# A change to a kernel

A Trainium2 kernel in raw Bass. Each change is traced through the code before it is run; then its result is given, and at the end why.

## The inputs

From the reference program:

~~~python
kernel_name = 'mk_flamingo_gated_d1_seqx_r4_4439c9'
~~~

The reference program's inputs, by name, type and shape:

~~~text
x: float32 [4, 512, 512]
ctx_2048: float32 [4, 512, 512]
g_xattn: float32 [1]
g_ffn: float32 [1]
L0_ffn_Wa: float32 [512, 1536]
L0_ffn_Wp: float32 [512, 512]
L0_ffn_w_std: float32 [16]
L0_ffn_w_rec: float32 [16]
~~~

## The kernel

This version passes the check below. Parts that the changes do not touch are left out, as marked.

~~~python
import concourse.bass as bass
from concourse import mybir
from concourse.alu_op_type import AluOpType as ALU
from contextlib import ExitStack
FP32 = mybir.dt.float32
FP32R = mybir.dt.float32r
BF16 = mybir.dt.bfloat16
U16 = mybir.dt.uint16
U32 = mybir.dt.uint32
ACT = mybir.ActivationFunctionType
AX = mybir.AxisListType
B, T, C = 4, 512, 512
H, D, R = 16, 32, 8
DS = D - R
P = 128
PV_ROWS = 64 + D + 1
NT = T // P
NK = C // P
NF = 3 * C
STEPS = H // 2
SLOTS = 4
SCALE = float(D) ** -0.5
FP8_MAX, ACT_EPS, W_EPS, LN_EPS = 448.0, 1e-4, 1e-6, 1e-5
MAGIC, MIN_NORMAL, EXPONENT_BITS = 1.5 * 2.0 ** 20, 2.0 ** -6, 0x7F80
MAX_UNITS = [[(3, 0)], [(2, 0), (0, 384)], [(1, 0)]]
EXP_UNITS = [[(0, 0)], [(1, 0), (3, 384)], [(2, 0)]]
PROB_COL = [0, 512, 1024, 896]
UNIT_COL = [0, 512, 1024]
UNIT_LEN = [512, 512, 256]
FILL = [
    ["Q2", "K2", "", ""],
    ["Q3", "W0", "", "W1"],
    ["K3", "W2", "", "W3"],
    ["X0", "X1", "", "S0"],
    ["X2 S1", "X3", "", "S2"],
    ["H0 S3", "H1", "", "H2"],
    ["H3", "q0", "", "k0"],
    ["q1", "k1", "", ""],
]
DOWN = {(1, 0): [0], (1, 2): [1], (2, 0): [2], (2, 2): [3], (2, 3): [4], (3, 0): [5], (3, 3): [6], (4, 0): [7]}
DVE_CHAIN, POOL_CHAIN = 43, 11
def pieces(gap, more):
    for name in gap.split():
        if more or name[0] in "VQK":
            yield name[0], int(name[1])
class Chain:
    def __init__(self, eng, sem):
        self.eng, self.sem, self.base, self.n = eng, sem, 0, 0
    def __call__(self, ins, wait=lambda eng, sem, count: eng.wait_ge(sem, count)):
        self.n += 1
        ins.then_inc(self.sem, 1)
        wait(self.eng, self.sem, self.base + self.n)
    def at(self, base):
        self.base, self.n = base, 0
def flamingo_block(nc, x, ctx, g_xattn, g_ffn, wa, wp, w_std, w_rec, out):
    es = ExitStack()
    with es:
        def sb(name, shape, dt=FP32):
            return es.enter_context(nc.sbuf_tensor(name, shape, dt))
        def pb(name, dt=FP32):
            return es.enter_context(nc.psum_tensor(name, [P, 512], dt))
        def sem(name):
            return es.enter_context(nc.semaphore(name))
# ... lines 64 to 79 left out
        def magic(n, k):
            if isinstance(n, int):
                place = (values if k < NT else x_all[:, 1, 2, :])[:, 256 * (k % 2):256 * (k % 2) + 256]
            else:
                place = y[:, k % 2, 256:512]
            return place.bitcast(BF16)
        ident = sb("ident", [P, P])
        ident_bf = sb("ident_bf", [P, P], BF16)
        future = sb("future", [P, P], BF16)
# ... lines 89 to 91 left out
        neg_half = sb("neg_half", [P, NT])
        spare = x_all[:, 1, 0, :]
        swap = spare[:, 256:256 + H * R].bitcast(U32).rearrange("p (h e) -> p h e", h=H)
        half = spare[:, 384:384 + 2 * H].rearrange("p (q h) -> p q h", q=2)
        tails = [x_all[:, 1, 1 + 2 * (i // 2), 256 * (i % 2):256 * (i % 2) + 2 * H * R]
                 .rearrange("p (q h e) -> p q h e", q=2, h=H) for i in range(NK)]
        late_raw = qk_hi[:].bitcast(FP32).rearrange("p g w t -> p (g w t)")[:, 0:NF]
        raw_w = [work[:, 0:NF], work[:, NF:2 * NF], work[:, 2 * NF:3 * NF], late_raw]
        raw_wp = y[:]
        first_x = qk_lo[:].bitcast(FP32).rearrange("p g w t -> p (g w) t")
        w_amax, w_top = sb("w_amax", [P, NT * NK]), sb("w_top", [P, NT * NK])
        w_up, w_down = sb("w_up", [P, NT * NK]), sb("w_down", [P, NT * NK])
        x_amax = sb("x_amax", [P, NT, NK])
        x_up, x_down = sb("x_up", [P, NT, NK]), sb("x_down", [P, NT, NK])
        bn1, mv1 = sb("bn1", [P, NT, 6]), sb("mv1", [P, NT, 2])
        bn2, mv2 = sb("bn2", [P, NT, 6]), sb("mv2", [P, NT, 2])
        rstd1, rstd2 = sb("rstd1", [P, NT]), sb("rstd2", [P, NT])
        row_max = sb("row_max", [P, 8])
        neg_max = sb("neg_max", [8, P], FP32R)
        rden = sb("rden", [P, 8])
        max_bank = [pb("max_bank0"), pb("max_bank1")]
        exp_bank = [pb("exp_bank0"), pb("exp_bank1")]
        pv_bank = pb("pv_bank")
        turn_bank = pb("turn_bank")
        turned_max = exp_bank[0][0:8, 0:P]
        mm_bank = [pb("mm_bank0"), pb("mm_bank1")]
        y_bank = [exp_bank[0], exp_bank[1], turn_bank, exp_bank[1]]
        s_begun = sem("s_begun")
        s_const = sem("s_const")
        s_cleared = sem("s_cleared")
        s_small = sem("s_small")
        s_tanh = sem("s_tanh")
        s_root = sem("s_root")
        s_wload = [sem(f"s_wload{i}") for i in range(NK + 1)]
        s_wscaled = sem("s_wscaled")
# ... lines 127 to 149 left out
        s_sm, s_max = sem("s_sm"), sem("s_max")
        s_mt, s_neg = sem("s_mt"), sem("s_neg")
        s_st, s_exp = sem("s_st"), sem("s_exp")
        s_causal = sem("s_causal")
        s_pv = sem("s_pv")
        s_pvcopy, s_pvt = sem("s_pvcopy"), sem("s_pvt")
        s_norm = sem("s_norm")
        s_yt, s_yhi, s_ylo = sem("s_yt"), sem("s_yhi"), sem("s_ylo")
        s_wpmm = sem("s_wpmm")
        s_outt = sem("s_outt")
# ... lines 160 to 162 left out
        FIRST_OUT = NT
        def wait_apart(eng, sem, count):
            if not isinstance(count, int):
                count = eng.to_reg(count)
                eng.wait_ge(s_begun, 1)
            eng.wait_ge(sem, count)
        def per_batch(eng, body):
            with eng.Fori(0, B - 1) as b:
                body(b, True)
            body(B - 1, False)
        FIRST_TURNS = [(name[0], int(name[1])) for name in "W0 X0 W1 W2 X1 W3 X2 X3 H0 H1 H2 H3".split()]
        def first_bank(p):
            return (turn_bank, exp_bank[0])[p % 2]
        block = es.enter_context(nc.Block())
        @block.sync
        def _(sp):
# ... lines 179 to 181 left out
            def load_tiles(n, parity):
                for i in range(NT):
                    sp.dma_start(x_all[:, parity, i, :], x_v[n, i, :, :]).then_inc(s_xload[i], 16)
            def load_ctx(n):
                for i in range(NT):
                    if isinstance(n, int):
                        src, dst = ctx_v[n, i, :, :], ctx_raw[:, i, :]
                    else:
                        src, dst = ctx_v[bass.ds(n, 1), i, :, :].rearrange("a p c -> p a c"), ctx_raw[:, i:i + 1, :]
                    sp.dma_start(dst, src).then_inc(s_ctxload[i], 16)
# ... lines 192 to 213 left out
            def body(b, more, ctx_more):
                if more:
                    for i in range(NT):
                        if isinstance(b, int):
                            dst, src = x_all[:, (b + 1) % 2, i, :], x_v[b + 1, i, :, :]
                        else:
                            dst = x_all[:, bass.ds((b + 1) % 2, 1), i, :]
                            src = x_v[bass.ds(b + 1, 1), i, :, :].rearrange("a p c -> p a c")
                        sp.dma_start(dst, src).then_inc(s_xload[i], 16)
                for u in range(SLOTS, STEPS):
                    stack(b, u)
                if ctx_more:
                    wait_apart(sp, s_scaled, 8 * b + 8 + NT)
                    load_ctx(b + 2)
                if more:
                    for u in range(SLOTS):
                        stack(b + 1, u)
                for i in range(NT):
                    wait_apart(sp, s_outt, FIRST_OUT + NT * b + i + 1)
                    if not isinstance(b, int):
                        sp.dma_start(out_v[bass.ds(b, 1), i, :, :].rearrange("a p c -> p a c"),
                                     x_all[:, bass.ds(b % 2, 1), i, :]).then_inc(s_store, 16)
                    else:
                        sp.dma_start(out_v[b, i, :, :], x_all[:, b % 2, i, :]).then_inc(s_store, 16)
                wait_apart(sp, s_store, 16 * NT * b + 16 * NT)
# ... lines 239 to 243 left out
        def _(pool):
            chain = Chain(pool, s_pool)
            pool.memset(neg_half[:], -0.5).then_inc(s_begun, 1)
            chain(pool.memset(ident[:], 0.0))
            chain(pool.affine_select(out=ident[:], in_=ident[:], compare_op=ALU.not_equal, fill=1.0,
                                     base=0, pattern=[[-1, P]], channel_multiplier=1))
            pool.tensor_copy(ident_bf[:], ident[:]).then_inc(s_const, 1)
            chain(pool.memset(future[:], 0.0))
            pool.affine_select(out=future[:], in_=future[:], compare_op=ALU.is_ge, fill=-3.0e38,
                               base=0, pattern=[[-1, P]], channel_multiplier=1).then_inc(s_const, 1)
            pool.wait_ge(s_const, 2)
# ... lines 255 to 257 left out
            chain(pool.memset(half, 0.5))
            def top(n):
                wait_apart(pool, s_amax, n + 1)
                pool.partition_all_reduce(w_top[:], w_amax[:], P, bass.bass_isa.ReduceOp.max).then_inc(s_top, 1)
            def inv_std(n, mv, rstd, lo, hi, var_sem, rstd_sem, count):
                wait_apart(pool, var_sem, count)
                chain(pool.tensor_scalar(rstd[:, lo:hi], mv[:, lo:hi, 1], LN_EPS, None, ALU.add))
                pool.tensor_tensor(rstd[:, lo:hi], rstd[:, lo:hi], neg_half[:, lo:hi], ALU.pow).then_inc(rstd_sem, 1)
            def inv_std1(n):
                inv_std(n, mv1, rstd1, 0, NT, s_var1, s_rstd1, n + 1)
            def inv_std2(n, pair):
                inv_std(n, mv2, rstd2, 2 * pair, 2 * pair + 2, s_x1, s_rstd2, NT * n + 2 * pair + 2)
            def blocks(ap):
                return ap.rearrange("p (k c) -> p k c", k=NK)
            def spread(scales):
                return scales.unsqueeze(2).broadcast_to([P, NK, P])
            def scale_up(n, k):
                buf = tile_buf[:, k % 4, :]
                if k < NT:
# ... lines 277 to 282 left out
                pool.tensor_tensor(blocks(buf), blocks(src), spread(up), ALU.mult).then_inc(s_scaled, 1)
            def quantise(n, k):
                buf = tile_buf[:, k % 4, :]
                pool.wait_ge(s_magic, 8 * n + k + 1)
                chain(pool.tensor_tensor(buf, buf, magic(n, k), ALU.add))
                pool.tensor_tensor(buf, buf, magic(n, k), ALU.subtract).then_inc(s_round, 1)
            def zero_future(b, u, j):
                wait_apart(pool, s_exp, 48 * b + 6 * u + 3 * j + 3)
                three = prob[j].rearrange("p (a c) -> p a c", c=256)[:, 0:5:2, 0:P]
                pool.affine_select(out=three, in_=three, compare_op=ALU.is_ge, fill=0.0,
                                   base=0, pattern=[[0, 3], [1, P]], channel_multiplier=-1)
                fourth = prob[j][:, PROB_COL[3]:PROB_COL[3] + P]
                last = pool.affine_select(out=fourth, in_=fourth, compare_op=ALU.is_ge, fill=0.0,
                                          base=0, pattern=[[1, P]], channel_multiplier=-1)
                if j:
                    last.then_inc(s_causal, 1)
# ... lines 299 to 311 left out
            def first_scale_up(i):
                pool.wait_ge(s_xscale, i - 1)
                buf = blocks(first_x[:, i, :])
                pool.tensor_tensor(buf, buf, spread(x_up[:, i, :]), ALU.mult).then_inc(s_scaled, 1)
            def first_round(i):
                buf = first_x[:, i, :]
                pool.wait_ge(s_magic, NT + i - 1)
                chain(pool.tensor_tensor(buf, buf, magic(0, NT + i), ALU.add))
                pool.tensor_tensor(buf, buf, magic(0, NT + i), ALU.subtract).then_inc(s_round, 1)
            inv_std1(0)
            top(0)
            scale_up(0, 0)
            scale_up(0, 1)
            for k in range(NT):
                quantise(0, k)
                if k + 2 < NT:
                    scale_up(0, k + 2)
            first_scale_up(2)
            first_scale_up(3)
            first_round(2)
            first_round(3)
            pool.wait_ge(s_small, 64)
            chain(pool.tensor_scalar(wsr_root[:], wsr[:], 1e-8, None, ALU.max))
            pool.tensor_tensor(wsr_root[:], wsr_root[:], half, ALU.pow).then_inc(s_root, 1)
            weight_lo(0)
            weight_lo(1)
            inv_std2(0, 0)
            weight_lo(2)
            inv_std2(0, 1)
            weight_lo(3)
            pool.wait_ge(s_whi, NK + 1)
            pool.tensor_tensor(wp_lo[:], raw_wp, wp_hi[:].bitcast(FP32), ALU.subtract).then_inc(s_wlo, 1)
            pool.sem_inc(s_scaled, 2)
            pool.sem_inc(s_round, 2)
            first = chain.n
            def body(b, more):
                n = b + 1
                chain.at(first + POOL_CHAIN * b)
                before = {0: [(top, ()), (scale_up, (0,)), (scale_up, (1,))], 4: [(inv_std2, (0,))], 5: [(inv_std2, (1,))]}
                after = {0: [(quantise, (0,)), (scale_up, (2,)), (quantise, (1,)), (inv_std1, ()), (scale_up, (3,))],
                         1: [(quantise, (2,)), (quantise, (3,)), (scale_up, (4,))],
                         2: [(scale_up, (5,)), (quantise, (4,)), (quantise, (5,)), (scale_up, (6,))],
                         3: [(scale_up, (7,)), (quantise, (6,)), (quantise, (7,))]}
                for u in range(STEPS):
                    for f, a in before.get(u, []) if more else []:
                        f(n, *a)
                    zero_future(b, u, 0)
                    zero_future(b, u, 1)
                    for f, a in after.get(u, []) if more else []:
                        f(n, *a)
                if more:
                    assert chain.n == POOL_CHAIN, chain.n
            per_batch(pool, body)
        @block.tensor
        def _(pe):
            def split_product(dst, l_hi, l_lo, r_hi, r_lo, done):
                for k in range(NK):
                    pe.matmul(dst, l_hi(k), r_hi(k), start=(k == 0), stop=False)
                    pe.matmul(dst, l_hi(k), r_lo(k), start=False, stop=False)
                    last = pe.matmul(dst, l_lo(k), r_hi(k), start=False, stop=(k == NK - 1))
                last.then_inc(done, 1)
            def turn(src, done, bank=turn_bank):
                for k in range(NK):
                    last = pe.transpose(bank[:, P * k:P * k + P], src[:, P * k:P * k + P], ident[:])
                last.then_inc(done, 1)
            def rows_of(t, i):
                return lambda k: t[:, k, P * i:P * i + P]
            def cols_of(t, lo, n):
                return lambda k: t[:, k, lo:lo + n]
            def side(kind, i, n, more, first=False):
                if kind in "WX":
                    k = i + (NT if kind == "X" else 0)
                    pe.wait_ge(s_quant, 8 * n + k + 1)
                    if k:
                        pe.wait_ge(s_tlo, 12 * n + k)
                    turn(tile_buf[:, k % 4, :], s_turn)
                elif kind == "H":
                    pe.wait_ge(s_hn, NT * n + i + 1)
                    pe.wait_ge(s_tlo, 12 * n + 8 + i)
                    turn(tile_buf[:, i % 4, :], s_turn)
                elif kind == "S":
                    if i >= 2:
                        pe.wait_ge(s_x1, NT * n + i - 1)
                    elif not first:
                        pe.wait_ge(s_qklo, 8 * n - 1 + i)
                    pe.wait_ge(s_tlo, 2 * NT if first else 12 * n + NT + i + 1)
                    split_product(mm_bank[i % 2][:], rows_of(xt_hi, i), rows_of(xt_lo, i),
                                  cols_of(wt_hi, 0, C), cols_of(wt_lo, 0, C), s_cross)
                elif kind == "V":
                    if i < 2:
                        pe.wait_ge(s_qklo, 1 + i if first else 8 * n + 3 + i)
                    else:
                        pe.wait_ge(s_vcopy, NT * n + i - 1)
                    split_product(mm_bank[i % 2][:], rows_of(xt_hi, i), rows_of(xt_lo, i),
                                  cols_of(w_hi, 2 * C, C), cols_of(w_lo, 2 * C, C), s_v)
                else:
                    w, g = (0 if kind in "qQ" else 1), i
                    if g == 0:
                        pe.wait_ge(s_x1, NT * n + 3 + w)
                    elif g == 2:
                        pe.wait_ge(s_vcopy, NT * n + 3 + w)
                        pe.wait_ge(s_qklo, 8 * n + 3 + w)
                        pe.wait_ge(s_outt, FIRST_OUT + NT * n - 1 + w)
                    else:
                        pe.wait_ge(s_qklo, 8 * n + 2 * g - 1 + w)
                    if g == 0:
                        pe.wait_ge(s_tlo, 12 * n + 12)
                    at = C * w + P * g
                    split_product(mm_bank[w][:], cols_of(w_hi, at, P), cols_of(w_lo, at, P),
                                  cols_of(xt_hi, 0, T), cols_of(xt_lo, 0, T), s_qk)
            def scores_for_max(n, u, j, k, first=False):
                s, unit = u % SLOTS, 3 * j + k
                if unit == 0:
                    pe.wait_ge(s_stack[s], 192 * (2 * n + u // SLOTS + 1))
                if unit >= 2 or not first:
                    pe.wait_ge(s_max, 48 * n + 6 * u + unit - 1)
                bank = max_bank[unit % 2]
                for i, col in MAX_UNITS[k]:
                    width = P * (i + 1)
                    pe.matmul(bank[:, col:col + width], q_stack[0:96, s, j, P * i:P * i + P],
                              k_stack[0:96, s, j, 0:width], start=True, stop=False)
                    last = pe.matmul(bank[:, col + P * i:col + width], ident_bf[:], future[:],
                                     start=False, stop=True)
                last.then_inc(s_sm, 1)
            def transpose_max(n, u):
                pe.wait_ge(s_max, 48 * n + 6 * u + 6)
                pe.transpose(turned_max, row_max[:], ident[:]).then_inc(s_mt, 1)
            def scores_t(b, u, j, k):
                s, unit = u % SLOTS, 3 * j + k
                if unit == 0:
                    pe.wait_ge(s_negrow[s], 16 * (2 * b + u // SLOTS + 1))
                if unit >= 2:
                    pe.wait_ge(s_exp, 48 * b + 6 * u + unit - 1)
                bank = exp_bank[unit % 2]
                for i, col in EXP_UNITS[k]:
                    last = pe.matmul(bank[:, col:col + T - P * i], k_stack[0:97, s, j, P * i:P * i + P],
                                     q_stack[0:97, s, j, P * i:T], start=True, stop=True)
                last.then_inc(s_st, 1)
            def weighted_values(b, u):
                if u == 0:
                    pe.wait_ge(s_vcopy, NT * b + NT)
                else:
                    pe.wait_ge(s_norm, 8 * b + u)
                pe.wait_ge(s_causal, 8 * b + u + 1)
                for m in range(NT):
                    for j in range(2):
                        last = pe.matmul(pv_bank[64 * j:64 * j + D + 1, P * m:T], v_aug[:, m, 2 * u + j, :],
                                         prob[j][:, PROB_COL[m]:PROB_COL[m] + T - P * m],
                                         start=(m == 0), stop=(m == NT - 1))
                last.then_inc(s_pv, 1)
            def turn_values(b, u):
                pe.wait_ge(s_pvcopy, 8 * b + u + 1)
                for i in range(NT):
                    last = pe.transpose(pv_bank[:, P * i:P * i + PV_ROWS], values[0:PV_ROWS, P * i:P * i + P],
                                        ident[0:PV_ROWS, 0:PV_ROWS])
                last.then_inc(s_pvt, 1)
            def turn_y(b, i):
                if i == 0:
                    pe.wait_ge(s_norm, 8 * b + 8)
                if i == 3:
                    pe.wait_ge(s_ylo, NT * b + 2)
                turn(y[:, i, :], s_yt, y_bank[i])
            def out_product(b, i, more):
                if i < 2 and more:
                    pe.wait_ge(s_vcopy, NT * b + NT + 3 + i)
                elif i < 2:
                    pe.wait_ge(s_qklo, 8 * b + 7 + i)
                else:
                    pe.wait_ge(s_outt, FIRST_OUT + NT * b + i - 1)
                pe.wait_ge(s_ylo, NT * b + i + 1)
                split_product(mm_bank[i % 2][:], rows_of(wt_hi, i), rows_of(wt_lo, i),
                              cols_of(wp_hi, 0, C), cols_of(wp_lo, 0, C), s_wpmm)
# ... lines 484 to 495 left out
                        side("S", k, 0, True, first=True)
            pe.wait_ge(s_tlo, 12)
            pe.wait_ge(s_wlo, NK)
            side("q", 0, 0, True)
            side("k", 0, 0, True)
            for i in range(3):
                side("V", i, 0, True, first=True)
            pe.wait_ge(s_const, 3)
            for unit in (0, 1):
                scores_for_max(0, 0, 0, unit, first=True)
            pe.wait_ge(s_vcopy, NT - 1)
            side("q", 1, 0, True)
            for unit in (2, 3):
                scores_for_max(0, 0, unit // 3, unit % 3, first=True)
            side("V", 3, 0, True, first=True)
            for unit in (4, 5):
                scores_for_max(0, 0, 1, unit - 3, first=True)
            transpose_max(0, 0)
            pe.wait_ge(s_vcopy, NT)
            side("k", 1, 0, True)
            pe.wait_ge(s_wlo, NK + 1)
            def body(b, more):
                def fill(u, gap):
                    for kind, i in pieces(FILL[u][gap], more):
                        side(kind, i, b if kind in "VQK" else b + 1, more)
                def max_pair(n, u, pair):
                    for unit in (2 * pair, 2 * pair + 1):
                        scores_for_max(n, u, unit // 3, unit % 3)
                def exp_pair(u, pair):
                    for unit in (2 * pair, 2 * pair + 1):
                        scores_t(b, u, unit // 3, unit % 3)
                for u in range(STEPS):
                    ahead = u + 1 < STEPS
                    if ahead:
                        max_pair(b, u + 1, 0)
                    if u:
                        weighted_values(b, u - 1)
                    exp_pair(u, 0)
                    if ahead:
                        max_pair(b, u + 1, 1)
                    fill(u, 0)
                    if u:
                        turn_values(b, u - 1)
                    exp_pair(u, 1)
                    if ahead:
                        max_pair(b, u + 1, 2)
                    fill(u, 1)
                    exp_pair(u, 2)
                    fill(u, 2)
                    if ahead:
                        pe.wait_ge(s_exp, 48 * b + 6 * u + 5)
                        transpose_max(b, u + 1)
                    fill(u, 3)
                weighted_values(b, STEPS - 1)
                n = b + 1
                if more:
                    side("V", 0, n, more)
                turn_values(b, STEPS - 1)
                if more:
                    side("V", 1, n, more)
                for i in range(3):
                    turn_y(b, i)
                if more:
                    max_pair(n, 0, 0)
                    side("V", 2, n, more)
                    max_pair(n, 0, 1)
                    side("V", 3, n, more)
                    max_pair(n, 0, 2)
                turn_y(b, 3)
                out_product(b, 0, more)
                if more:
                    pe.wait_ge(s_ylo, NT * b + 1)
                    transpose_max(n, 0)
                for i in range(1, NT):
                    out_product(b, i, more)
            per_batch(pe, body)
        @block.scalar
        def _(act):
            act.dma_start(gates[:, 0:1], g_xattn.partition_broadcast(P)).then_inc(s_small, 16)
            act.dma_start(gates[:, 1:2], g_ffn.partition_broadcast(P)).then_inc(s_small, 16)
            act.dma_start(wsr[:, 0, :], w_std.partition_broadcast(P)).then_inc(s_small, 16)
            act.dma_start(wsr[:, 1, :], w_rec.partition_broadcast(P)).then_inc(s_small, 16)
            act.wait_ge(s_small, 64)
            act.activation(gates[:], gates[:], ACT.Tanh).then_inc(s_tanh, 1)
            def turned_hi(k, n):
                act.wait_ge(s_turn, 12 * n + k + 1)
                dst = (wt_hi if k < NT else xt_hi)[:, :, P * (k % 4):P * (k % 4) + P]
                act.activation(dst, turn_bank[:].rearrange("p (k c) -> p k c", k=NK), ACT.Copy).then_inc(s_thi, 1)
            def scale_down(n, k):
                act.wait_ge(s_round, 8 * n + k + 1)
                for j in range(NK):
                    down = w_down[:, NK * k + j:NK * k + j + 1] if k < NT else x_down[:, k - NT, j:j + 1]
                    part = tile_buf[:, k % 4, P * j:P * j + P]
                    last = act.activation(part, part, ACT.Copy, scale=down)
                last.then_inc(s_quant, 1)
            def qk_split_hi(w, g, n, first=False):
                if not first and w == 0:
                    for s in (2 * g % SLOTS, 2 * g % SLOTS + 1):
                        act.wait_ge(s_stack[s], 192 * (2 * n + g // 2))
                act.wait_ge(s_qk, 8 * n + 2 * g + w + 1)
                act.activation(qk_hi[:, g % 2, w, :], mm_bank[w][:], ACT.Copy).then_inc(s_qkhi, 1)
            def side(kind, i, n):
                if kind in "WXH":
                    turned_hi("WXH".index(kind) * NT + i, n)
                elif kind == "V":
                    act.wait_ge(s_v, NT * n + i + 1)
                    act.activation(v_aug[:, i, :, 0:D], mm_bank[i % 2][:].rearrange("p (h d) -> p h d", h=H),
                                   ACT.Copy).then_inc(s_vcopy, 1)
                elif kind in "qkQK":
                    qk_split_hi(0 if kind in "qQ" else 1, i, n)
            def negate_max(n, u):
                s = u % SLOTS
                act.wait_ge(s_mt, 8 * n + u + 1)
                act.activation(neg_max[:], turned_max, ACT.Copy, scale=-1.0).then_inc(s_neg, 1)
                act.wait_ge(s_neg, 8 * n + u + 1)
                act.dma_start(q_stack[96:97, s, :, :].rearrange("p j (i t) -> p (j i) t", i=NT).bitcast(FP32),
                              neg_max[:].bitcast(FP32)).then_inc(s_negrow[s], 16)
            def copy_values(b, u):
                act.wait_ge(s_pv, 8 * b + u + 1)
                act.activation(values[0:PV_ROWS, :], pv_bank[0:PV_ROWS, :], ACT.Copy).then_inc(s_pvcopy, 1)
            def exponentials(b, u, j, k):
                act.wait_ge(s_st, 48 * b + 6 * u + 3 * j + k + 1)
                act.activation(prob[j][:, UNIT_COL[k]:UNIT_COL[k] + UNIT_LEN[k]],
                               exp_bank[(3 * j + k) % 2][:, 0:UNIT_LEN[k]], ACT.Exp, scale=SCALE).then_inc(s_exp, 1)
            def first_hi(p):
                kind, i = FIRST_TURNS[p]
                act.wait_ge(s_turn, p + 1)
                act.activation((wt_hi if kind == "W" else xt_hi)[:, :, P * i:P * i + P],
                               first_bank(p)[:].rearrange("p (k c) -> p k c", k=NK), ACT.Copy).then_inc(s_thi, 1)
            def first_down(p):
# ... lines 626 to 630 left out
                for j in range(NK):
                    if kind == "W":
                        part, down = tile_buf[:, i, P * j:P * j + P], w_down[:, NK * i + j:NK * i + j + 1]
                    else:
                        part, down = first_x[:, i, P * j:P * j + P], x_down[:, i, j:j + 1]
                    last = act.activation(part, part, ACT.Copy, scale=down)
                last.then_inc(s_quant, 1)
            for p in range(2 * NT):
# ... lines 639 to 643 left out
                act.wait_ge(s_wscaled, k + 1)
                raw = raw_w[k]
                act.activation(w_hi[:, k, 0:2 * C].rearrange("p (h e) -> p h e", e=D)[:, :, 0:DS],
                               raw[:, 0:2 * H * DS].rearrange("p (h e) -> p h e", e=DS), ACT.Copy)
                act.activation(w_hi[:, k, 0:2 * C].rearrange("p (h e) -> p h e", e=D)[:, :, DS:D],
                               tails[k].rearrange("p q h e -> p (q h) e"), ACT.Copy)
                act.activation(w_hi[:, k, 2 * C:NF], raw[:, 2 * H * DS:2 * H * DS + C], ACT.Copy).then_inc(s_whi, 1)
            for p in range(2 * NT, 3 * NT):
                first_hi(p)
            qk_split_hi(0, 0, 0, first=True)
            qk_split_hi(1, 0, 0, first=True)
            act.wait_ge(s_wload[NK], 16)
            act.activation(wp_hi[:], raw_wp, ACT.Copy).then_inc(s_whi, 1)
            for i in range(3):
                side("V", i, 0)
            qk_split_hi(0, 1, 0, first=True)
            side("V", 3, 0)
            negate_max(0, 0)
            qk_split_hi(1, 1, 0, first=True)
            def body(b, more):
                def fill(u, gap):
                    for kind, i in pieces(FILL[u][gap], more):
                        side(kind, i, b if kind in "VQK" else b + 1)
                def down(u, gap):
                    for k in DOWN.get((u, gap), []) if more else []:
                        scale_down(b + 1, k)
                def exp_pair(u, pair):
                    for unit in (2 * pair, 2 * pair + 1):
                        exponentials(b, u, unit // 3, unit % 3)
                def y_hi(i):
                    act.wait_ge(s_yt, NT * b + i + 1)
                    act.activation(wt_hi[:, :, P * i:P * i + P], y_bank[i][:].rearrange("p (k c) -> p k c", k=NK),
                                   ACT.Copy).then_inc(s_yhi, 1)
                for u in range(STEPS):
                    if u:
                        copy_values(b, u - 1)
                    for pair in range(3):
                        exp_pair(u, pair)
                        down(u, pair)
                        fill(u, pair)
                    if u + 1 < STEPS:
                        negate_max(b, u + 1)
                    down(u, 3)
                    fill(u, 3)
                copy_values(b, STEPS - 1)
                if more:
                    side("V", 0, b + 1)
                    side("V", 1, b + 1)
                for i in range(3):
                    y_hi(i)
                if more:
                    side("V", 2, b + 1)
                    side("V", 3, b + 1)
                y_hi(3)
                if more:
                    negate_max(b + 1, 0)
            per_batch(act, body)
        @block.vector
        def _(dve):
            chain = Chain(dve, s_dve)
            def x_tile(n, i):
                return x_all[:, n % 2, i, :] if isinstance(n, int) else x_all[:, bass.ds(n % 2, 1), i, :]
            def like_x(ap, n):
                return ap if isinstance(n, int) else ap.unsqueeze(1)
            def ctx_maximum(n, i):
                dve.wait_ge(s_ctxload[i], 16 * n + 16)
                last = dve.tensor_reduce(w_amax[:, NK * i:NK * i + NK],
                                         ctx_raw[:, i, :].rearrange("p (k c) -> p k c", k=NK),
                                         AX.X, ALU.max, apply_absolute_value=True)
                if i == NT - 1:
                    last.then_inc(s_amax, 1)
            def scales(amax, up, down, eps):
                chain(dve.tensor_scalar(down, amax, eps, None, ALU.max))
                chain(dve.reciprocal(up, down))
                dve.tensor_scalar(up, up, FP8_MAX, None, ALU.mult)
                return dve.tensor_scalar(down, down, 1.0 / FP8_MAX, None, ALU.mult)
            def ctx_scales(n):
                dve.wait_ge(s_top, n + 1)
                scales(w_top[:], w_up[:], w_down[:], W_EPS).then_inc(s_wscale, 1)
            def x_stat(n, i):
                wait_apart(dve, s_xload[i], 16 * n + 16)
                last = dve.bn_stats(bn1[:, i, :], x_tile(n, i))
                if i == NT - 1:
                    chain(last, wait_apart)
                    for t in range(NT):
                        last = dve.bn_aggr(mv1[:, t, :], bn1[:, t, :])
                    last.then_inc(s_var1, 1)
            def layernorm_x(n, i, first=False):
                if i == 0:
                    dve.wait_ge(s_rstd1, n + 1)
# ... lines 734 to 743 left out
                else:
                    last.then_inc(s_xscale, 1)
            def rounding(n, k):
                dve.wait_ge(s_scaled, 8 * n + k + 1)
                m = magic(n, k)
                chain(dve.tensor_scalar(m.bitcast(U16), tile_buf[:, k % 4, :].bitcast(U16)[:, 1::2],
                                        EXPONENT_BITS, None, ALU.bitwise_and))
                dve.tensor_scalar(m, m, MIN_NORMAL, MAGIC, ALU.max, ALU.mult).then_inc(s_magic, 1)
            def turned_lo(k, n):
                dve.wait_ge(s_thi, 12 * n + k + 1)
                hi, lo = (wt_hi, wt_lo) if k < NT else (xt_hi, xt_lo)
                cols = slice(P * (k % 4), P * (k % 4) + P)
                dve.tensor_tensor(lo[:, :, cols], turn_bank[:].rearrange("p (k c) -> p k c", k=NK),
                                  hi[:, :, cols].bitcast(FP32), ALU.subtract).then_inc(s_tlo, 1)
            def residual(n, i):
                dve.wait_ge(s_cross, NT * n + i + 1)
                chain(dve.scalar_tensor_tensor(x_tile(n, i), like_x(mm_bank[i % 2][:], n), gates[:, 0:1],
                                               x_tile(n, i), ALU.mult, ALU.add), wait_apart)
                chain(dve.bn_stats(bn2[:, i, :], x_tile(n, i)), wait_apart)
                dve.bn_aggr(mv2[:, i, :], bn2[:, i, :]).then_inc(s_x1, 1)
            def layernorm_x1(n, i):
                if i % 2 == 0:
                    dve.wait_ge(s_rstd2, 2 * n + i // 2 + 1)
                dve.wait_ge(s_turn, 12 * n + NT + i + 1)
                dve.tensor_scalar(like_x(tile_buf[:, i, :], n), x_tile(n, i), mv2[:, i, 0:1],
                                  rstd2[:, i:i + 1], ALU.subtract, ALU.mult).then_inc(s_hn, 1)
            def qk_split_lo(w, g, n):
                dve.wait_ge(s_qkhi, 8 * n + 2 * g + w + 1)
                dve.tensor_tensor(qk_lo[:, g % 2, w, :], mm_bank[w][:], qk_hi[:, g % 2, w, :].bitcast(FP32),
                                  ALU.subtract).then_inc(s_qklo, 1)
            def side(kind, i, n):
                if kind in "WXH":
                    turned_lo("WXH".index(kind) * NT + i, n)
                elif kind == "S":
                    residual(n, i)
                elif kind in "qkQK":
                    qk_split_lo(0 if kind in "qQ" else 1, i, n)
            def maxima(n, u, j, k):
                unit = 3 * j + k
                dve.wait_ge(s_sm, 48 * n + 6 * u + unit + 1)
                for i, col in MAX_UNITS[k]:
                    last = dve.tensor_reduce(row_max[:, NT * j + i:NT * j + i + 1],
                                             max_bank[unit % 2][:, col:col + P * (i + 1)], AX.X, ALU.max)
                last.then_inc(s_max, 1)
            def normalise(b, u):
                dve.wait_ge(s_pvt, 8 * b + u + 1)
                pv = pv_bank[:].rearrange("p (i j e) -> p j i e", j=2, i=NT)
                rd = rden[:].rearrange("p (j i) -> p j i", j=2)
                chain(dve.reciprocal(rd, pv[:, :, :, D]))
                dve.tensor_tensor(y[:, :, 2 * D * u:2 * D * u + 2 * D].rearrange("p i (j d) -> p j i d", j=2),
                                  pv[:, :, :, 0:D], rd.unsqueeze(3).broadcast_to([P, 2, NT, D]),
                                  ALU.mult).then_inc(s_norm, 1)
            def first_magic(i):
                if i >= 2:
                    dve.wait_ge(s_scaled, NT + i - 1)
                m = magic(0, NT + i)
                chain(dve.tensor_scalar(m.bitcast(U16), first_x[:, i, :].bitcast(U16)[:, 1::2],
                                        EXPONENT_BITS, None, ALU.bitwise_and))
                return dve.tensor_scalar(m, m, MIN_NORMAL, MAGIC, ALU.max, ALU.mult)
            def first_rounding(i):
                buf = first_x[:, i, :]
                blocks = buf.rearrange("p (k c) -> p k c", k=NK)
                chain(dve.tensor_tensor(blocks, blocks, x_up[:, i, :].unsqueeze(2).broadcast_to([P, NK, P]), ALU.mult))
                chain(first_magic(i))
                chain(dve.tensor_tensor(buf, buf, magic(0, NT + i), ALU.add))
                dve.tensor_tensor(buf, buf, magic(0, NT + i), ALU.subtract).then_inc(s_xround, 1)
            def first_lo(p):
                kind, i = FIRST_TURNS[p]
                dve.wait_ge(s_thi, p + 1)
                hi, lo = (wt_hi, wt_lo) if kind == "W" else (xt_hi, xt_lo)
                cols = slice(P * i, P * i + P)
                dve.tensor_tensor(lo[:, :, cols], first_bank(p)[:].rearrange("p (k c) -> p k c", k=NK),
                                  hi[:, :, cols].bitcast(FP32), ALU.subtract).then_inc(s_tlo, 1)
# ... lines 817 to 832 left out
            for i in range(NT):
                x_stat(0, i)
            for i in range(NT):
                ctx_maximum(0, i)
            ctx_scales(0)
            layernorm_x(0, 0, first=True)
            rounding(0, 0)
            rounding(0, 1)
            first_rounding(0)
            layernorm_x(0, 1, first=True)
            rounding(0, 2)
            rounding(0, 3)
            first_rounding(1)
            layernorm_x(0, 2, first=True)
            first_lo(0)
            first_lo(1)
            layernorm_x(0, 3, first=True)
            first_magic(2).then_inc(s_magic, 1)
            first_lo(2)
# ... lines 852 to 863 left out
            residual(0, 2)
            layernorm_x1(0, 0)
            layernorm_x1(0, 1)
            residual(0, 3)
            first_lo(8)
            first_lo(9)
            layernorm_x1(0, 2)
            layernorm_x1(0, 3)
            first_lo(10)
            first_lo(11)
            qk_split_lo(0, 0, 0)
            qk_split_lo(1, 0, 0)
            maxima(0, 0, 0, 0)
            maxima(0, 0, 0, 1)
            qk_split_lo(0, 1, 0)
            maxima(0, 0, 0, 2)
            maxima(0, 0, 1, 0)
            maxima(0, 0, 1, 1)
            maxima(0, 0, 1, 2)
            qk_split_lo(1, 1, 0)
            dve.sem_inc(s_magic, 2)
            dve.sem_inc(s_xscale, 2)
            first = chain.n
            dve.sem_inc(s_outt, FIRST_OUT)
            own = {(0, -2): [(ctx_maximum, (0,)), (ctx_maximum, (1,))], (0, -1): [(ctx_maximum, (2,)), (ctx_maximum, (3,))],
                   (0, 0): [(ctx_scales, ()), (x_stat, (0,))],
                   (0, 1): [(rounding, (0,)), (x_stat, (1,))], (0, 2): [(rounding, (1,)), (x_stat, (2,))],
                   (0, 3): [(x_stat, (3,))],
                   (1, 0): [(rounding, (2,))], (1, 2): [(rounding, (3,))], (1, 3): [(layernorm_x, (0,))],
                   (2, -1): [(rounding, (4,))],
                   (2, 1): [(layernorm_x, (1,))], (2, 2): [(rounding, (5,))],
                   (2, 3): [(layernorm_x, (2,))],
                   (3, 0): [(layernorm_x, (3,))], (3, 1): [(rounding, (6,))], (3, 2): [(rounding, (7,))],
                   (4, 2): [(layernorm_x1, (0,)), (layernorm_x1, (1,))],
                   (5, 2): [(layernorm_x1, (2,)), (layernorm_x1, (3,))]}
            def body(b, more):
                n = b + 1
                chain.at(first + DVE_CHAIN * b)
                def fill(u, gap):
                    for kind, i in pieces(FILL[u][gap], more):
                        side(kind, i, b if kind in "VQK" else n)
                def beside(u, gap):
                    for f, a in own.get((u, gap), []) if more else []:
                        f(n, *a)
                def max_pair(n, u, pair):
                    for unit in (2 * pair, 2 * pair + 1):
                        maxima(n, u, unit // 3, unit % 3)
                for u in range(STEPS):
                    if u + 1 < STEPS:
                        max_pair(b, u + 1, 0)
                    beside(u, -2)
                    if u + 1 < STEPS:
                        max_pair(b, u + 1, 1)
                    beside(u, -1)
                    fill(u, 0)
                    if u:
                        normalise(b, u - 1)
                    beside(u, 0)
                    if u + 1 < STEPS:
                        max_pair(b, u + 1, 2)
                    for gap in (1, 2, 3):
                        fill(u, gap)
                        beside(u, gap)
                normalise(b, STEPS - 1)
                def y_lo(i):
                    dve.wait_ge(s_yhi, NT * b + i + 1)
                    dve.tensor_tensor(wt_lo[:, :, P * i:P * i + P], y_bank[i][:].rearrange("p (k c) -> p k c", k=NK),
                                      wt_hi[:, :, P * i:P * i + P].bitcast(FP32), ALU.subtract).then_inc(s_ylo, 1)
                for i in range(3):
                    y_lo(i)
                if more:
                    for pair in range(3):
                        max_pair(n, 0, pair)
                y_lo(3)
                for i in range(NT):
                    dve.wait_ge(s_wpmm, NT * b + i + 1)
                    dve.scalar_tensor_tensor(x_tile(b, i), like_x(mm_bank[i % 2][:], b), gates[:, 1:2],
                                             x_tile(b, i), ALU.mult, ALU.add).then_inc(s_outt, 1)
                if more:
                    assert chain.n == DVE_CHAIN, chain.n
            per_batch(dve, body)
_INS = ["x", "ctx_2048", "g_xattn", "g_ffn", "L0_ffn_Wa", "L0_ffn_Wp", "L0_ffn_w_std", "L0_ffn_w_rec"]
def kernel(**inputs):
# ... lines 947 to 951 left out
    for name in _INS:
        a = np.ascontiguousarray(inputs[name])
        arrays[f"in_{name}"] = a
        args.append(nc.dram_tensor(f"in_{name}", a.shape, mybir.dt.from_np(a.dtype), kind="ExternalInput").ap())
    out = nc.dram_tensor("out", (B, T, C), FP32, kind="ExternalOutput").ap()
# ... lines 957 to 960 left out
~~~

## The check

Each version is built for the chip and then run in the instruction-level simulator with its race detector on. The run must end, and the outputs must be finite and agree with the reference within bounds. A version can fail by a data race, a semaphore race, a deadlock, NaN or inf, wrong values, a read of memory that it has not written, or a refusal by the build. The simulator fills memory that was never written with NaN and refuses most reads of bytes that still belong to an earlier tile.

## Change 1, to the kernel above

~~~diff
--- before.py
+++ after.py
@@ -28,16 +28,16 @@
 UNIT_COL = [0, 512, 1024]
 UNIT_LEN = [512, 512, 256]
 FILL = [
-    ["Q2", "K2", "", ""],
+    ["Q2", "", "K2", ""],
     ["Q3", "W0", "", "W1"],
     ["K3", "W2", "", "W3"],
-    ["X0", "X1", "", "S0"],
-    ["X2 S1", "X3", "", "S2"],
-    ["H0 S3", "H1", "", "H2"],
-    ["H3", "q0", "", "k0"],
-    ["q1", "k1", "", ""],
+    ["X0", "X1", "S0", "X2"],
+    ["S1", "X3", "S2", ""],
+    ["S3", "H0", "", "H1"],
+    ["H2", "H3", "q0", ""],
+    ["k0", "", "q1", "k1"],
 ]
-DOWN = {(1, 0): [0], (1, 2): [1], (2, 0): [2], (2, 2): [3], (2, 3): [4], (3, 0): [5], (3, 3): [6], (4, 0): [7]}
+DOWN = {(1, 0): [0], (1, 3): [1], (2, 0): [2], (2, 3): [3, 4], (3, 0): [5], (3, 2): [6], (4, 0): [7]}
 DVE_CHAIN, POOL_CHAIN = 43, 11
 def pieces(gap, more):
     for name in gap.split():
@@ -106,7 +106,7 @@
         bn1, mv1 = sb("bn1", [P, NT, 6]), sb("mv1", [P, NT, 2])
         bn2, mv2 = sb("bn2", [P, NT, 6]), sb("mv2", [P, NT, 2])
         rstd1, rstd2 = sb("rstd1", [P, NT]), sb("rstd2", [P, NT])
-        row_max = sb("row_max", [P, 8])
+        row_max = sb("row_max", [P, 2, 8])
         neg_max = sb("neg_max", [8, P], FP32R)
         rden = sb("rden", [P, 8])
         max_bank = [pb("max_bank0"), pb("max_bank1")]
@@ -347,11 +347,16 @@
             def body(b, more):
                 n = b + 1
                 chain.at(first + POOL_CHAIN * b)
-                before = {0: [(top, ()), (scale_up, (0,)), (scale_up, (1,))], 4: [(inv_std2, (0,))], 5: [(inv_std2, (1,))]}
-                after = {0: [(quantise, (0,)), (scale_up, (2,)), (quantise, (1,)), (inv_std1, ()), (scale_up, (3,))],
-                         1: [(quantise, (2,)), (quantise, (3,)), (scale_up, (4,))],
-                         2: [(scale_up, (5,)), (quantise, (4,)), (quantise, (5,)), (scale_up, (6,))],
-                         3: [(scale_up, (7,)), (quantise, (6,)), (quantise, (7,))]}
+                before = {0: [(top, ()), (scale_up, (0,)), (scale_up, (1,))],
+                          1: [(scale_up, (3,)), (quantise, (2,))],
+                          2: [(scale_up, (5,)), (quantise, (4,))],
+                          3: [(scale_up, (7,)), (quantise, (6,))],
+                          4: [(inv_std2, (0,))],
+                          5: [(inv_std2, (1,))]}
+                after = {0: [(quantise, (0,)), (scale_up, (2,)), (quantise, (1,)), (inv_std1, ())],
+                         1: [(quantise, (3,)), (scale_up, (4,))],
+                         2: [(quantise, (5,)), (scale_up, (6,))],
+                         3: [(quantise, (7,))]}
                 for u in range(STEPS):
                     for f, a in before.get(u, []) if more else []:
                         f(n, *a)
@@ -435,7 +440,7 @@
                 last.then_inc(s_sm, 1)
             def transpose_max(n, u):
                 pe.wait_ge(s_max, 48 * n + 6 * u + 6)
-                pe.transpose(turned_max, row_max[:], ident[:]).then_inc(s_mt, 1)
+                pe.transpose(turned_max, row_max[:, u % 2, :], ident[:]).then_inc(s_mt, 1)
             def scores_t(b, u, j, k):
                 s, unit = u % SLOTS, 3 * j + k
                 if unit == 0:
@@ -510,7 +515,6 @@
             side("V", 3, 0, True, first=True)
             for unit in (4, 5):
                 scores_for_max(0, 0, 1, unit - 3, first=True)
-            transpose_max(0, 0)
             pe.wait_ge(s_vcopy, NT)
             side("k", 1, 0, True)
             pe.wait_ge(s_wlo, NK + 1)
@@ -529,30 +533,30 @@
                     if ahead:
                         max_pair(b, u + 1, 0)
                     if u:
+                        pe.wait_ge(s_exp, 48 * b + 6 * u - 1)
+                    transpose_max(b, u)
+                    fill(u, 0)
+                    if u:
                         weighted_values(b, u - 1)
                     exp_pair(u, 0)
                     if ahead:
                         max_pair(b, u + 1, 1)
-                    fill(u, 0)
+                    fill(u, 1)
                     if u:
                         turn_values(b, u - 1)
                     exp_pair(u, 1)
                     if ahead:
                         max_pair(b, u + 1, 2)
-                    fill(u, 1)
+                    fill(u, 2)
                     exp_pair(u, 2)
-                    fill(u, 2)
-                    if ahead:
-                        pe.wait_ge(s_exp, 48 * b + 6 * u + 5)
-                        transpose_max(b, u + 1)
                     fill(u, 3)
-                weighted_values(b, STEPS - 1)
                 n = b + 1
                 if more:
                     side("V", 0, n, more)
-                turn_values(b, STEPS - 1)
+                weighted_values(b, STEPS - 1)
                 if more:
                     side("V", 1, n, more)
+                turn_values(b, STEPS - 1)
                 for i in range(3):
                     turn_y(b, i)
                 if more:
@@ -563,9 +567,6 @@
                     max_pair(n, 0, 2)
                 turn_y(b, 3)
                 out_product(b, 0, more)
-                if more:
-                    pe.wait_ge(s_ylo, NT * b + 1)
-                    transpose_max(n, 0)
                 for i in range(1, NT):
                     out_product(b, i, more)
             per_batch(pe, body)
@@ -658,7 +659,6 @@
                 side("V", i, 0)
             qk_split_hi(0, 1, 0, first=True)
             side("V", 3, 0)
-            negate_max(0, 0)
             qk_split_hi(1, 1, 0, first=True)
             def body(b, more):
                 def fill(u, gap):
@@ -674,17 +674,20 @@
                     act.wait_ge(s_yt, NT * b + i + 1)
                     act.activation(wt_hi[:, :, P * i:P * i + P], y_bank[i][:].rearrange("p (k c) -> p k c", k=NK),
                                    ACT.Copy).then_inc(s_yhi, 1)
+                def evacuate(u, gap):
+                    down(u, gap)
+                    fill(u, gap)
                 for u in range(STEPS):
+                    negate_max(b, u)
+                    evacuate(u, 0)
                     if u:
                         copy_values(b, u - 1)
-                    for pair in range(3):
-                        exp_pair(u, pair)
-                        down(u, pair)
-                        fill(u, pair)
-                    if u + 1 < STEPS:
-                        negate_max(b, u + 1)
-                    down(u, 3)
-                    fill(u, 3)
+                    exp_pair(u, 0)
+                    evacuate(u, 1)
+                    exp_pair(u, 1)
+                    evacuate(u, 2)
+                    exp_pair(u, 2)
+                    evacuate(u, 3)
                 copy_values(b, STEPS - 1)
                 if more:
                     side("V", 0, b + 1)
@@ -695,8 +698,6 @@
                     side("V", 2, b + 1)
                     side("V", 3, b + 1)
                 y_hi(3)
-                if more:
-                    negate_max(b + 1, 0)
             per_batch(act, body)
         @block.vector
         def _(dve):
@@ -782,7 +783,7 @@
                 unit = 3 * j + k
                 dve.wait_ge(s_sm, 48 * n + 6 * u + unit + 1)
                 for i, col in MAX_UNITS[k]:
-                    last = dve.tensor_reduce(row_max[:, NT * j + i:NT * j + i + 1],
+                    last = dve.tensor_reduce(row_max[:, u % 2, NT * j + i:NT * j + i + 1],
                                              max_bank[unit % 2][:, col:col + P * (i + 1)], AX.X, ALU.max)
                 last.then_inc(s_max, 1)
             def normalise(b, u):
@@ -885,17 +886,16 @@
             dve.sem_inc(s_xscale, 2)
             first = chain.n
             dve.sem_inc(s_outt, FIRST_OUT)
-            own = {(0, -2): [(ctx_maximum, (0,)), (ctx_maximum, (1,))], (0, -1): [(ctx_maximum, (2,)), (ctx_maximum, (3,))],
-                   (0, 0): [(ctx_scales, ()), (x_stat, (0,))],
-                   (0, 1): [(rounding, (0,)), (x_stat, (1,))], (0, 2): [(rounding, (1,)), (x_stat, (2,))],
-                   (0, 3): [(x_stat, (3,))],
-                   (1, 0): [(rounding, (2,))], (1, 2): [(rounding, (3,))], (1, 3): [(layernorm_x, (0,))],
-                   (2, -1): [(rounding, (4,))],
-                   (2, 1): [(layernorm_x, (1,))], (2, 2): [(rounding, (5,))],
-                   (2, 3): [(layernorm_x, (2,))],
-                   (3, 0): [(layernorm_x, (3,))], (3, 1): [(rounding, (6,))], (3, 2): [(rounding, (7,))],
-                   (4, 2): [(layernorm_x1, (0,)), (layernorm_x1, (1,))],
-                   (5, 2): [(layernorm_x1, (2,)), (layernorm_x1, (3,))]}
+            own = {(0, -1): [(ctx_maximum, (0,)), (ctx_maximum, (1,)), (ctx_maximum, (2,)), (ctx_maximum, (3,))],
+                   (0, 0): [(ctx_scales, ())], (0, 1): [(x_stat, (0,)), (x_stat, (1,))],
+                   (0, 2): [(rounding, (0,)), (x_stat, (2,))], (0, 3): [(x_stat, (3,)), (rounding, (1,))],
+                   (1, -1): [(rounding, (2,))], (1, 1): [(rounding, (3,))], (1, 2): [(layernorm_x, (0,))],
+                   (2, -1): [(layernorm_x, (1,))],
+                   (2, 0): [(rounding, (4,))], (2, 2): [(rounding, (5,)), (layernorm_x, (2,))],
+                   (2, 3): [(layernorm_x, (3,))],
+                   (3, 0): [(rounding, (6,))], (3, 1): [(rounding, (7,))],
+                   (5, -1): [(layernorm_x1, (0,)), (layernorm_x1, (1,))],
+                   (5, 1): [(layernorm_x1, (2,)), (layernorm_x1, (3,))]}
             def body(b, more):
                 n = b + 1
                 chain.at(first + DVE_CHAIN * b)
@@ -911,17 +911,18 @@
                 for u in range(STEPS):
                     if u + 1 < STEPS:
                         max_pair(b, u + 1, 0)
-                    beside(u, -2)
+                    beside(u, -1)
+                    fill(u, 0)
+                    beside(u, 0)
                     if u + 1 < STEPS:
                         max_pair(b, u + 1, 1)
-                    beside(u, -1)
-                    fill(u, 0)
+                    fill(u, 1)
+                    beside(u, 1)
                     if u:
                         normalise(b, u - 1)
-                    beside(u, 0)
                     if u + 1 < STEPS:
                         max_pair(b, u + 1, 2)
-                    for gap in (1, 2, 3):
+                    for gap in (2, 3):
                         fill(u, gap)
                         beside(u, gap)
                 normalise(b, STEPS - 1)
~~~

### Trace

1. Diff, in order.
 - FILL and DOWN: gaps move for PE, ACT and DVE (K2, X2, S0–S3, H0–H3, q0, k0, q1, k1; `scale_down` 1, 3, 4, 6).
 - `row_max` becomes [P,2,8], indexed by `u % 2` in `maxima` and `transpose_max`.
 - Pool `before`/`after`: `scale_up` and `quantise` of k=2..7 move around `zero_future`.
 - PE: `transpose_max(b,u)` moves into step u behind `s_exp >= 48b+6u-1`. Both earlier calls for u=0 and the `s_ylo` wait go. `V0` precedes `weighted_values(7)`; `V1` precedes `turn_values(7)`.
 - ACT: `negate_max(b,u)` opens step u; gap 0 precedes `copy_values`.
 - DVE: `own` is rescheduled; gap 0 precedes max pair 1, gap 1 precedes `normalise`.

2. `row_max`. Operands are legal: a [P,8] slice into `pe.transpose`, a [P,1] reduce output. Growth is 32 bytes a partition. Can `maxima(u+2)` overwrite half `u%2` before `transpose_max(u)` has read it? It waits `s_sm` from `scores_for_max(u+2)`, issued in PE step u+1, after `transpose_max(u)` in step u; the Trainium skill's TensorE page has matmuls complete in program order. Boundary: `maxima(n,0)` writes half 0, last read by `transpose_max(b,6)`; `maxima(n,1)` writes half 1, last read by (b,7), earlier on PE. Before the read, `s_max >= 48n+6u+6` covers six units. Ordered.

3. `turned_max` = `exp_bank[0][0:8]`. For u=3, b=0 the wait is 17 = step 2 units 0..4, so unit 4, the last reader of `exp_bank[0]`, is done; unit 5 uses bank 1. For u=0 the removed `s_ylo` wait must be replaced: `out_product(b,i)` waits `s_ylo >= 4b+i+1` for i up to 3, and the next body's transpose follows on PE. At b=0, `pe.wait_ge(s_tlo, 12)` covers `first_bank` readers. Then `scores_t` unit 0 overwrites the bank only after `s_negrow`, whose DMA follows `s_neg`. Unit 1 into `exp_bank[1]`: `negate_max(u)` follows exp units 4, 5 of u-1 on ACT's FIFO, and for u>0 `weighted_values` also waits `s_causal`. No bank conflict.

4. `neg_max` and row 96 of `q_stack`. `negate_max(u)` rewrites `neg_max`; is DMA u-1 finished? `s_mt` for u follows `scores_t(u-1)` on PE, which waited that DMA's `s_negrow`. Slot u%4 was last read by `scores_t(u-4)`, earlier still. The semaphore counts 16(2b+u//4+1) are unchanged. Who makes row 96 for (0,0), now that the prologue pair is gone? Body b=0 step 0: PE does max pair (1,0), needing `s_max` 5 and 6, supplied by the DVE prologue, then `transpose_max(0,0)`; ACT begins with `negate_max`. Count 8n+u+1 stays aligned.

5. `V0` before `weighted_values(7)`: could ACT overwrite `v_aug[:,0]` while PE reads it? ACT runs `copy_values(7)` first, waiting `s_pv >= 8b+8`, then V0's copy. Closed. `V1` needs `s_qklo` 8n+4, from k1 at gap (7,3), before DVE's `normalise(7)`; no cycle. `mm_bank` 0 and 1 are free by `s_qklo` 8n+3 and 8n+4.

6. Fill sequence. It is Q2 K2 Q3 W0 W1 K3 W2 W3 X0 X1 S0 X2 S1 X3 S2 S3 H0..H3 q0 k0 q1 k1; only H0/S3 swap. S3 needs `s_x1` 4n+2 and `s_tlo` 12n+8, both before. H_i overwrites `xt_hi` columns read by S_i, which now all precede. PE, ACT and DVE visit gaps in compatible places: PE gap 0 comes before `weighted_values(u-1)`, ACT gap 0 before `copy_values(u-1)`, DVE gap 0 between max pairs 0 and 1. Max pair 1 waits units 0, 1; max pair 2 waits units 2, 3; DVE has these in order.

7. Pool against DVE and ACT, the deadlock candidate. Pool: su0 su1 | zf0 | q0 su2 q1 inv | su3 q2 | zf1 | q3 su4 | su5 q4 | zf2 | q5 su6 | su7 q6 | zf3 | q7.
 - r2 at (1,-1) needs su2, after zf0: step 0 exponentials need no Pool work. r3 at (1,1) needs su3, placed before zf1. q2 needs r2, done.
 - r4 at (2,0) needs su4, after zf1 and q3; r3 is earlier. r5 at (2,2) needs su5, before zf2. q4 needs r4, which precedes max pair 1.
 - r6 at (3,0) needs su6, r7 at (3,1) needs su7; q6 precedes zf3.
 - ACT `scale_down(6)` at (3,2) sits between exponentials of step 3. If q6 followed zf3 this would hang; it does not, q6 needing only r6. `scale_down(5)` at (3,0) needs q5, after zf2. `scale_down(7)` at (4,0) needs q7, after zf3. Each earlier one is in place before its turn.
 No cycle.

8. `magic` slots k%2 in y. r(k+2) overwrites slot k%2: r2 waits su2 after q0, r3 waits su3 after q1, r4 su4 after q2, r5 su5 after q3, r6 su6 after q4, r7 su7 after q5. All hold. `normalise(4)` writes y columns 256 on only after zf4, hence after q7.

9. Layer norm and second norm. ln0 (1,2), ln1 (2,-1), ln2 (2,2), ln3 (2,3); part of `layernorm_x` and `scale_up` is left out, so their destination and slot waits are unseen. W0, W1, W2, W3 turn at (1,1), (1,3), (2,1), (2,3), each at or before its ln on DVE, so a wait on those turns would be met; r4 and r5 precede ln2. Pool `inv_std2` before step 4 waits residual 1, DVE gap (4,0); PE's S1 there needs no zf4. Pair 1 waits residual 3 at (5,0); `layernorm_x1(0,1)` at (5,-1) needs pair 0 only; pair (2,3) at (5,1) comes after. H0 at (5,1) needs `s_hn` 1, given at (5,-1).

10. Chain totals: the same functions are called the same number of times (Pool: 8 + 3 = 11), so both asserts hold. `load_ctx` waits `s_scaled` 8b+12, su3, which now arrives later; `stack` is partly left out, but its printed consumers keep their group order.

11. No fault follows. The riskiest access is the u=0 transpose into `exp_bank[0]`, closed by `pe.wait_ge(s_ylo, NT * b + i + 1)` in `out_product`; next is q6 against `scale_down(6)`, closed by its place before zf3. The remaining doubt is in the omitted lines. The forecast is a pass.

Verdict before the run: it passes the check (chance of passing: 85 in 100).

### Result

The version passed the check.

## Why change 1 passed

A near version deadlocked:

~~~text
DeadlockException: Deadlock detected!
simulate(): machine quiescent with 12 timeline(s) still parked — deadlock:
  Core 0: ACT waits for PL, PL waits for ACT.
  The program has branches, so an instruction said to be still to come may never run.
  Core 0: ACT is stuck at I-3180 (Activation, kernel.py:585): s_round (Sem132) is 14 and must be >= 15. PL I-792 (TensorTensor, kernel.py:288) adds 1 on each pass of its loop, and PL is stuck in that loop at I-890; 7 more instructions would add to it.
[cut]
~~~

From that version to this one:

~~~diff
--- before.py
+++ after.py
@@ -348,9 +348,14 @@
                 n = b + 1
                 chain.at(first + POOL_CHAIN * b)
-                before = {0: [(top, ()), (scale_up, (0,)), (scale_up, (1,))], 4: [(inv_std2, (0,))], 5: [(inv_std2, (1,))]}
-                after = {0: [(quantise, (0,)), (scale_up, (2,)), (quantise, (1,)), (inv_std1, ()), (scale_up, (3,))],
-                         1: [(quantise, (2,)), (quantise, (3,)), (scale_up, (4,))],
-                         2: [(scale_up, (5,)), (quantise, (4,)), (quantise, (5,)), (scale_up, (6,))],
-                         3: [(scale_up, (7,)), (quantise, (6,)), (quantise, (7,))]}
+                before = {0: [(top, ()), (scale_up, (0,)), (scale_up, (1,))],
+                          1: [(scale_up, (3,)), (quantise, (2,))],
+                          2: [(scale_up, (5,)), (quantise, (4,))],
+                          3: [(scale_up, (7,)), (quantise, (6,))],
+                          4: [(inv_std2, (0,))],
+                          5: [(inv_std2, (1,))]}
+                after = {0: [(quantise, (0,)), (scale_up, (2,)), (quantise, (1,)), (inv_std1, ())],
+                         1: [(quantise, (3,)), (scale_up, (4,))],
+                         2: [(quantise, (5,)), (scale_up, (6,))],
+                         3: [(quantise, (7,))]}
                 for u in range(STEPS):
                     for f, a in before.get(u, []) if more else []:
~~~

The place most easily broken is `DOWN` entry `(3, 2): [6]`. ACT now runs `scale_down(b + 1, 6)` between `exp_pair(3, 1)` and `exp_pair(3, 2)`, so only units 0 to 3 of step 3 have been exponentiated. Its wait is `act.wait_ge(s_round, 8 * n + k + 1)`: 15 for n = 1, k = 6.

Pool's `zero_future(b, 3, 1)` waits for `s_exp` at 48b+24, while ACT has reached 48b+22. A `quantise(6)` placed behind it can therefore never run. The new `3: [(scale_up, (7,)), (quantise, (6,))]` in `before` puts it ahead. It needs `rounding(6)` at DVE (3, 0) and `scale_up(6)`, which follows `zero_future` of step 2; neither needs units 4 and 5 of step 3.

The near version kept `3: [(scale_up, (7,)), (quantise, (6,)), (quantise, (7,))]` in `after`. Its message fits: ACT stuck with `s_round` at 14 and needing 15, that is 8 plus `quantise` 0 to 5. Pool's stuck place, I-890, is likely the second `zero_future` of step 3; the message does not name it. In the earlier passing kernel `(3, 3): [6]` stood after the last exponentials, which protected the same Pool order.

The rule comes from the code: each engine issues its waits in program order, so a cycle between two queues never ends.

On a chip. No chip run of this version is shown, and a pass in the simulator leaves that open.

The trace in hindsight. The forecast was right. Step 7 decided it: "If q6 followed zf3 this would hang" is what the near version ran into.

False words: Step 1, "S0–S3" and "`scale_down` 1, 3, 4, 6": S1, S3 and `scale_down` 4 keep their gaps; "k=2..7 move around `zero_future`": only q2, su5, q4, su7 and q6 cross one. Step 7, "step 0 exponentials need no Pool work": units 4 and 5 follow `max_pair(b, u + 1, 2)` on PE, which needs maxima DVE issues after `ctx_scales` waits for Pool's `top`; harmless, since `top` comes first. Step 10, su3 "now arrives later" is not shown: its place in Pool's order is unchanged, though `rounding(1)`, which `quantise(1)` ahead of it needs, moved behind `x_stat(3)` on DVE.

Step 9 rested partly on the left-out `layernorm_x` and `scale_up`, step 10 on `stack`; the pass settles these for the simulator only.

To carry over. When a wait is moved to between two halves of a producer's work, check that the engine it waits on has not queued the awaited instruction behind a wait for the second half.
